# A change to a kernel

A Trainium2 kernel in Tile for eight cores. Each change is traced through the code before it is run; then its result is given, and at the end why.

## The inputs

From the reference program:

~~~python
kernel_name = 'mk_hybrid_d1_jaxref_r8_95f911'
~~~

The reference program's inputs, by name, type and shape, before any split over the cores:

~~~text
L0_attn_a_x: bfloat16 [2, 1024, 128]
L0_attn_a_W_kv_down: bfloat16 [128, 128]
L0_attn_a_W_k_up: bfloat16 [128, 128]
L0_attn_a_W_v_up: bfloat16 [128, 128]
L0_attn_a_W_q: bfloat16 [128, 128]
L0_attn_a_W_q_rope: bfloat16 [128, 32]
L0_attn_a_W_k_rope: bfloat16 [128, 32]
L0_attn_a_W_o: bfloat16 [128, 128]
L0_attn_b_qkv_weights: bfloat16 [128, 384]
L0_ffn_router_w: bfloat16 [8, 128]
L0_ffn_w1: bfloat16 [8, 128, 512]
L0_ffn_b1: bfloat16 [8, 512]
L0_ffn_w2: bfloat16 [8, 512, 128]
L0_ffn_b2: bfloat16 [8, 128]
~~~

## The kernel

This version passes the check below.

~~~python
import numpy as np
import ml_dtypes
from concourse import mybir
import concourse.bass as bass
BF = mybir.dt.bfloat16
F32 = mybir.dt.float32
AF = mybir.ActivationFunctionType
ALU = mybir.AluOpType
AX = mybir.AxisListType
EPS = 1e-5
CAP = 257
GROUPS = [list(range(8))]
def input_shard_spec():
    return {"L0_attn_a_x": ("core_a", None, None)}
def _bf(a):
    return np.ascontiguousarray(np.asarray(a, dtype=np.float32).astype(ml_dtypes.bfloat16))
def _constants():
    p = np.arange(128)
    ident = np.eye(128)
    s2 = np.zeros((128, 128))
    for a in range(2):
        for b in range(2):
            for r in range(32):
                s2[64 + 32 * a + r, 64 + 32 * b + r] = 1
    mid = np.eye(128) - 1.0 / 128
    blk = (p[:, None] // 64 == p[None, :] // 64) * 1.0
    hma = np.where(p[:, None] < 64, (p[:, None] // 8 == np.arange(8)[None, :]), 1.0)
    hmb = (p[:, None] % 16 == np.arange(16)[None, :]) * 1.0
    cst = np.concatenate([ident, s2, mid, blk, hma, hmb], axis=1)
    inv = 1.0 / 10000.0 ** (np.arange(0, 32, 2, dtype=np.float32) / 32)
    inv = inv.astype(np.float32)
    f = np.concatenate([inv, inv])
    def table(t, head):
        ang = (t.astype(np.float32)[None, :] * f[:, None]).astype(np.float32)
        return np.concatenate([np.full((64, len(t)), head), np.cos(ang), np.sin(ang)], axis=0)
    kt = table(np.arange(1024), 1.0)
    m = np.arange(256)
    per_core, causal = [], []
    for c in range(4):
        t = 128 * (m // 32) + 4 * (m % 32) + c
        causal.append(np.concatenate([(np.arange(1024)[None, :] <= t[128 * a:128 * a + 128][:, None]) * 1.0 for a in range(2)], axis=1))
        mask = (p[:, None] <= 4 * np.arange(32)[None, :] + c) * 1.0
        pick = (p[:, None] < 16) * (p[:, None] % 8 == 2 * c + p[None, :] // 64) * 1.0
        own = (p[:, None] == 4 * np.arange(32)[None, :] + c) * 1.0
        per_core.append(np.concatenate([table(t, 0.0), mask, pick, own], axis=1))
    j = p % 64
    q = 1.0 / 64
    cf = np.stack([j * q, j * q**2 - q, -q + 0 * j, j * q**3 - q**2, -q**2 + 0 * j,
                   (p < 64) * q**3, (p >= 64) * q**3, (p == 0) * 1.0, (p == 64) * 1.0,
                   np.full(128, EPS), np.full(128, -0.5)] + [np.full(128, -0.5)] * 5, axis=1)
    return _bf(cst), _bf(kt), _bf(np.stack(per_core)), _bf(np.stack(causal)), np.ascontiguousarray(cf.astype(np.float32))
def kernel(tc, ins, outs):
    nc = tc.nc
    x = ins["L0_attn_a_x"]
    out = outs[0]
    cst_np, kt_np, pc_np, ca_np, cf_np = _constants()
    cst_d = nc.inline_tensor(cst_np, name="cst")
    kt_d = nc.inline_tensor(kt_np, name="ktab")
    pc_d = nc.inline_tensor(pc_np, name="percore")
    ca_d = nc.inline_tensor(ca_np, name="causal")
    cf_d = nc.inline_tensor(cf_np, name="cf")
    pid = nc.partition_id()
    c = pid % 4
    r0 = (pid // 4) * 4
    with tc.sbuf_pool(name="sb", bufs=1) as sb, \
            tc.sbuf_pool(name="wk", bufs=2) as wk, \
            tc.psum_pool(name="big", bufs=6) as big, \
            tc.psum_pool(name="sm", bufs=2) as sm, \
            tc.manual_schedule():
        def t(shape, dt, name):
            return sb.tile(shape, dt, name=name)
        def w(shape, dt, name, bufs=2):
            return wk.tile(shape, dt, name=name, bufs=bufs)
        def ps(shape, dt=F32):
            return sm.tile(shape, dt, name="ps")
        def psbig(shape, dt=F32):
            return big.tile(shape, dt, name="pb")
        early = [True]
        def ph(shape, dt=F32):
            return psbig(shape, dt) if early[0] else ps(shape, dt)
        V, A, P, PE = nc.vector, nc.scalar, nc.gpsimd, nc.tensor
        xb = t([128, 8, 128], BF, "xb")
        xv = x[0].rearrange("(a p) d -> p a d", p=128)
        cst = t([128, 536], BF, "cst_s")
        wd = t([128, 128], BF, "wd")
        fr = t([128, 320], BF, "fr")
        wq = t([128, 160], BF, "wq")
        kt = t([128, 1024], BF, "kt")
        pc = t([128, 448], BF, "pc")
        cf = t([128, 16], F32, "cf")
        nc.sync.dma_start(out=xb[:, 0:4, :], in_=xv[:, 0:4, :])
        A.dma_start(out=wd[:], in_=ins["L0_attn_a_W_kv_down"][:, :])
        A.dma_start(out=cst[:], in_=cst_d[:, :])
        zer = t([128, 512], BF, "zer")
        V.memset(zer[:], 0.0)
        epst = t([128, 1], F32, "epst")
        V.memset(epst[:], EPS)
        dum = t([128, 1], F32, "dum")
        P.dma_start(out=wq[:, 0:128], in_=ins["L0_attn_a_W_q"][:, :])
        P.dma_start(out=wq[:, 128:160], in_=ins["L0_attn_a_W_q_rope"][:, :])
        A.dma_start(out=fr[:, 0:128], in_=ins["L0_attn_a_W_k_up"][:, :])
        A.activation(out=dum[:], in_=epst[:], func=AF.Sqrt)
        A.dma_start(out=fr[:, 128:160], in_=ins["L0_attn_a_W_k_rope"][:, :])
        A.dma_start(out=fr[:, 192:320], in_=ins["L0_attn_a_W_v_up"][:, :])
        nc.sync.dma_start(out=xb[:, 4:8, :], in_=xv[:, 4:8, :])
        nc.sync.dma_start(out=pc[:], in_=pc_d[bass.ds(c, 1), :, :].rearrange("o p f -> p (o f)"))
        nc.sync.dma_start(out=kt[:, 0:512], in_=kt_d[:, 0:512])
        nc.sync.dma_start(out=kt[:, 512:1024], in_=kt_d[:, 512:1024])
        nc.sync.dma_start(out=cf[:], in_=cf_d[:, :])
        wo = t([128, 128], BF, "wo")
        nc.sync.dma_start(out=wo[:], in_=ins["L0_attn_a_W_o"][:, :])
        rw = t([8, 128], BF, "rw")
        nc.sync.dma_start(out=rw[:], in_=ins["L0_ffn_router_w"][:, :])
        w1 = t([128, 8, 512], BF, "w1")
        w1b = t([127, 8, 512], BF, "w1b")
        w1d = ins["L0_ffn_w1"]
        nc.sync.dma_start(out=w1[0:127, :, :], in_=w1d[:, 0:127, :].rearrange("e d h -> d e h"))
        nc.sync.dma_start(out=w1[127:128, :, :], in_=ins["L0_ffn_b1"][:, :].unsqueeze(0))
        nc.sync.dma_start(out=w1b[:], in_=w1d[:, 127:128, :].rearrange("e o h -> o e h").broadcast_to([127, 8, 512]))
        wqkv = t([128, 384], BF, "wqkv")
        nc.sync.dma_start(out=wqkv[:], in_=ins["L0_attn_b_qkv_weights"][:, :])
        tril = t([128, 2, 1024], BF, "tril")
        nc.sync.dma_start(out=tril[:], in_=ca_d[bass.ds(c, 1), :, :].rearrange("o p (a f) -> p (o a) f", a=2))
        w2 = t([128, 8, 4, 128], BF, "w2")
        nc.sync.dma_start(out=w2[:], in_=ins["L0_ffn_w2"][:, :, :].rearrange("e (k p) d -> p e k d", k=4))
        b2 = t([1, 8, 128], BF, "b2")
        nc.sync.dma_start(out=b2[:], in_=ins["L0_ffn_b2"][:, :].unsqueeze(0))
        ident, s2, mid, blk = (cst[:, 128 * i:128 * i + 128] for i in range(4))
        hmas, hmbs = cst[:, 512:520], cst[:, 520:536]
        mask, pick, own = pc[:, 256:288], pc[0:16, 288:416], pc[:, 416:448]
        wqa = t([128, 2, 128], BF, "wqa")
        wqr = t([128, 128], BF, "wqr")
        P.memset(wqa[:], 0.0)
        P.memset(wqr[:], 0.0)
        va = t([128, 8, 16, 9], BF, "va")
        P.memset(va[:, :, :, 8:9], 1.0)
        hma = t([128, 8, 128], BF, "hma")
        hmb = t([128, 16, 128], BF, "hmb")
        ones = t([128, 128], BF, "ones")
        identf = t([128, 128], F32, "identf")
        onesf = t([128, 128], F32, "onesf")
        pt = [t([128, 4, 16, 128], BF, "pt0"), t([128, 8, 16, 128], BF, "pt1")]
        zf = [t([128, 128], BF, f"zf{i}") for i in range(2)]
        nh = t([128, 4], F32, "nh")
        V.memset(nh[:], -0.5)
        def rstd(mv, n, name):
            ve = w([128, n], F32, "ve" + name)
            V.tensor_scalar_add(ve[:], mv[:, :, 1], EPS)
            r = w([128, n], F32, "rs" + name)
            P.tensor_tensor(r[:], ve[:], nh[:, 0:n], ALU.pow)
            return r
        def stats(srcs, name):
            n = len(srcs)
            st = w([128, n, 6], F32, "st" + name)
            mv = w([128, n, 2], F32, "mv" + name)
            for a, s in enumerate(srcs):
                V.bn_stats(st[:, a, :], s)
            for a in range(n):
                V.bn_aggr(mv[:, a, :], st[:, a, :])
            return mv
        warm = psbig([128, 512])
        def fill(n, dst=None):
            for _ in range(n):
                PE.matmul((warm if dst is None else dst)[:], lhsT=zer[:, 0:128], rhs=zer[:], start=True, stop=True)
        fill(6)
        tp = ps([128, 128], BF)
        PE.transpose(tp[:], wd[:], ident)
        wdT = t([128, 128], BF, "wdT")
        A.copy(wdT[:], tp[:])
        P.tensor_copy(wqr[:, 64:96], wq[:, 128:160])
        P.tensor_copy(wqr[:, 112:128], wq[:, 128:144])
        P.tensor_copy(wqa[:, :, 0:64], wq[:, 0:128].rearrange("p (g f) -> p g f", g=2))
        P.tensor_copy(hma[:], hmas.unsqueeze(2).broadcast_to([128, 8, 128]))
        V.tensor_scalar_mul(wqr[:, 96:112], wq[:, 144:160], -1.0)
        mv0 = stats([xb[:, a, :] for a in range(4)], "x0")
        sd = w([128, 4], F32, "sd")
        A.activation(out=sd[:], in_=mv0[:, :, 1], func=AF.Sqrt, bias=epst[:])
        r0_ = w([128, 4], F32, "r0_")
        V.reciprocal(r0_[:], sd[:])
        P.tensor_scalar_mul(fr[:, 160:176], fr[:, 144:160], -1.0)
        P.tensor_copy(fr[:, 176:192], fr[:, 128:144])
        A.activation(out=dum[:], in_=sd[:, 0:1], func=AF.Exp)
        fill(5)
        fp = ps([128, 320])
        PE.matmul(fp[:], lhsT=wdT[:], rhs=fr[:], start=True, stop=True)
        wka = t([128, 2, 128], BF, "wka")
        wva = t([128, 128], BF, "wva")
        A.copy(wka[:, :, 0:64], fp[:, 0:128].rearrange("p (g f) -> p g f", g=2))
        A.copy(wka[:, :, 64:128], fp[:, 128:192].unsqueeze(1).broadcast_to([128, 2, 64]))
        A.copy(wva[:], fp[:, 192:320])
        ztA = t([128, 1024], BF, "ztA")
        ka = t([128, 2, 1024], BF, "ka")
        zo = t([128, 2, 128], BF, "zo")
        qa = [t([128, 2, 8, 128], BF, f"qa{i}") for i in range(2)]
        zz = [t([128, 4, 128], BF, f"zz{q}") for q in range(2)]
        def z_norm(q, mv, r, a, eng):
            eng.tensor_scalar(zz[q][:, a, :], xb[:, 4 * q + a, :], mv[:, a, 0:1], r[:, a:a + 1], ALU.subtract, ALU.mult)
        def own_z(hf, eng_copy):
            tz = ph([128, 128])
            for i in range(4):
                PE.matmul(tz[:, 32 * i:32 * i + 32], lhsT=zz[hf][:, i, :], rhs=own, start=(i == 0), stop=(i == 3), skip_group_check=True)
            eng_copy(zo[:, hf, :], tz[:])
        def q_proj(hf):
            qp = ps([128, 128])
            PE.matmul(qp[:], lhsT=wqr[:], rhs=zo[:, hf, :], start=True, stop=True)
            pr = w([128, 128], BF, "pr")
            V.tensor_mul(pr[:], qp[:], pc[:, 128 * hf:128 * hf + 128])
            return pr
        def q_sum(hf, pr, eng_copy):
            qp2 = ps([128, 2, 128])
            for g in range(2):
                PE.matmul(qp2[:, g, :], lhsT=wqa[:, g, :], rhs=zo[:, hf, :], start=(g == 0), stop=False, skip_group_check=True)
            for g in range(2):
                PE.matmul(qp2[:, g, :], lhsT=s2, rhs=pr[:], start=False, stop=True, skip_group_check=True)
            qb = w([128, 2, 128], BF, "qb")
            eng_copy(qb[:], qp2[:])
            return qb
        def q_expand(hf, qb, u, g=None):
            for gg in (range(2) if g is None else (g,)):
                V.tensor_mul(qa[hf][:, gg, :, 64 * u:64 * u + 64], qb[:, gg, 64 * u:64 * u + 64].unsqueeze(1).broadcast_to([128, 8, 64]), hma[:, :, 0:64])
        def k_first():
            kp = ph([128, 2, 128])
            for g in range(2):
                PE.matmul(kp[:, g, :], lhsT=wka[:, g, :], rhs=ztA[:, 0:128], start=True, stop=True)
            V.tensor_mul(ka[:, :, 0:128], kp[:], kt[:, 0:128].unsqueeze(1).broadcast_to([128, 2, 128]))
        def k_rest(g):
            kp = ph([128, 384])
            PE.matmul(kp[:], lhsT=wka[:, g, :], rhs=ztA[:, 128:512], start=True, stop=True)
            V.tensor_mul(ka[:, g, 128:512], kp[:], kt[:, 128:512])
        def z_trans(q, eng_copy):
            tz = ps([128, 4, 128], BF)
            for a in range(4):
                PE.transpose(tz[:, a, :], zz[q][:, a, :], ident)
            eng_copy(ztA[:, 512 * q:512 * q + 512], tz[:].rearrange("p a f -> p (a f)"))
        def k_proj(q, g):
            kp = ph([128, 512])
            PE.matmul(kp[:], lhsT=wka[:, g, :], rhs=ztA[:, 512 * q:512 * q + 512], start=True, stop=True)
            V.tensor_mul(ka[:, g, 512 * q:512 * q + 512], kp[:], kt[:, 512 * q:512 * q + 512])
        def v_proj(q, eng_copy):
            vp = ph([128, 4, 128])
            for a in range(4):
                J = 4 * q + a
                PE.matmul(vp[:, a, :], lhsT=ztA[:, 128 * J:128 * J + 128], rhs=wva[:], start=True, stop=True)
            eng_copy(va[:, 4 * q:4 * q + 4, :, 0:8], vp[:].rearrange("p a (h f) -> p a h f", h=16))
        def drain(*gens):
            live = list(gens)
            while live:
                live = [g for g in live if next(g, StopIteration) is not StopIteration]
        fill(3)
        for a in range(4):
            z_norm(0, mv0, r0_, a, V)
        z_trans(0, A.copy)
        own_z(0, A.copy)
        mv1 = stats([xb[:, 4 + a, :] for a in range(4)], "x1")
        r1_ = rstd(mv1, 4, "x")
        fill(1)
        pr = q_proj(0)
        fill(1)
        qb = q_sum(0, pr, A.copy)
        fill(1)
        k_first()
        fill(3)
        q_expand(0, qb, 0)
        q_expand(0, qb, 1)
        for a in range(4):
            z_norm(1, mv1, r1_, a, V)
        k_rest(0)
        def pool_fills():
            for J, n in ((1, 32), (2, 64), (3, 96)):
                P.memset(pt[0][:, J, :, 0:n], 0.0)
            P.memset(ones[:], 1.0)
            P.memset(onesf[:], 1.0)
            for J, n in ((1, 32), (2, 64), (3, 96)):
                P.memset(pt[1][:, J + 4, :, 0:n], 0.0)
            for i in range(2):
                P.memset(zf[i][:, 127:128], 1.0)
        pool_fills()
        wqb = t([128, 128], BF, "wqb")
        wkb = t([128, 8, 2, 32], BF, "wkb")
        def pool_late():
            P.tensor_copy(identf[:], ident)
            P.tensor_copy(hmb[:], hmbs.unsqueeze(2).broadcast_to([128, 16, 128]))
            P.tensor_copy(wqb[:].rearrange("d (b h) -> d b h", b=8), wqkv[:, 0:128].rearrange("d (h b) -> d b h", b=8))
            P.memset(wkb[:], 0.0)
            for par in range(2):
                P.tensor_copy(wkb[:, :, par, 16 * par:16 * par + 16], wqkv[:, 128:256].rearrange("d (h j) -> d j h", j=8))
        early[0] = False
        class Attn:
            def __init__(self, k_lhsT, q_rhs, scale, pre=None):
                self.k, self.q, self.scale, self.pre = k_lhsT, q_rhs, scale, pre
                self.units = []
                for hf in range(2):
                    b = 4 * hf
                    tri = [("p", b, 0), ("p", b, 2), ("p", b + 1, 2), ("s", b + 1, b + 3), ("p", b + 2, 2)]
                    full = [("p", J, il) for J in range(b) for il in (0, 2)]
                    done = [[], [b], [], [b + 1], [b + 2, b + 3]] + [[J] if il else [] for _, J, il in full]
                    for (kind, J, o), d in zip(tri + full, done):
                        if kind == "p":
                            msk = [(J, o)] if J == b + o else []
                            self.units.append((hf, ("p", J, o, 0), [], []))
                            self.units.append((hf, ("p", J, o, 1), msk, d))
                        else:
                            self.units.append((hf, ("s", J, J - b, 0), [(J, J - b)], []))
                            self.units.append((hf, ("s", o, o - b, 0), [(o, o - b)], d))
                self.acc = [None, None]
                self.bank = [None, None]
                self.n = [0, 0]
            def front(self, idx):
                hf, (kind, J, o, g), _, _ = self.units[idx]
                P_ = pt[hf]
                if kind == "p":
                    s = psbig([128, 8, 64])
                    PE.matmul(s[:], lhsT=self.k(g, J), rhs=self.q(hf, g, 32 * o, 64), start=True, stop=True)
                    A.activation(out=P_[:, J, 8 * g:8 * g + 8, 32 * o:32 * o + 64], in_=s[:], func=AF.Exp, scale=self.scale)
                else:
                    s = psbig([128, 16, 32])
                    for g in range(2):
                        PE.matmul(s[:, 8 * g:8 * g + 8, :], lhsT=self.k(g, J), rhs=self.q(hf, g, 32 * o, 32), start=True, stop=True)
                    A.activation(out=P_[:, J, :, 32 * o:32 * o + 32], in_=s[:], func=AF.Exp, scale=self.scale)
            def domask(self, idx):
                hf, _, msk, _ = self.units[idx]
                for JJ, il in msk:
                    sl = pt[hf][:, JJ, :, 32 * il:32 * il + 32]
                    V.tensor_mul(sl, sl, mask.unsqueeze(1).broadcast_to([128, 16, 32]))
            def back(self, idx):
                hf, _, _, dn = self.units[idx]
                nJ = 4 if hf == 0 else 8
                for J in dn:
                    if self.acc[hf] is None:
                        self.bank[hf] = ph([128, 512])
                        self.acc[hf] = self.bank[hf][:, 0:144].rearrange("p (h f) -> p h f", h=16)
                    acc = self.acc[hf]
                    first = self.n[hf] == 0
                    self.n[hf] += 1
                    for h in range(16):
                        PE.matmul(acc[:, h, :], lhsT=pt[hf][:, J, h, :], rhs=va[:, J, h, :], start=(first and h == 0), stop=(self.n[hf] == nJ), skip_group_check=True)
                return self.n[hf] == nJ and dn
            def run(self, sides, post):
                N = len(self.units)
                self.av = 0
                for idx in range(N):
                    self.front(idx)
                    if idx > 1:
                        self.domask(idx - 2)
                    if idx % 2:
                        sides[:] = [g for g in sides if next(g, StopIteration) is not StopIteration]
                    lag = 6 if idx < 20 else 4 if idx < 28 else 3
                    while self.av <= idx - lag:
                        if self.back(self.av):
                            sides.append(post(0))
                        self.av += 1
                drain(*sides)
        rT = t([128, 8], BF, "rT")
        rawT = t([128, 128], BF, "rawT")
        xr = [t([128, 128], F32, f"xr{i}") for i in range(2)]
        x2 = [t([128, 128], F32, f"x2{i}") for i in range(2)]
        def router_weights():
            tpr = ps([128, 8], BF)
            PE.transpose(tpr[:], rw[:], ident[0:8, 0:8])
            rT0 = t([128, 8], BF, "rT0")
            V.tensor_copy(rT0[:], tpr[:])
            yield
            rp2 = ps([128, 8])
            PE.matmul(rp2[:], lhsT=mid, rhs=rT0[:], start=True, stop=True)
            V.tensor_scalar_mul(rT[:], rp2[:], 0.5)
            yield
        def w1_prep():
            for e in range(8):
                V.tensor_sub(w1[0:127, e], w1[0:127, e], w1b[:, e])
                yield
        base_e = t([128, 1], F32, "base_e")
        V.memset(base_e[:], float(np.e))
        fl = t([1, 4], mybir.dt.int32, "fl")
        GE = (mybir.EngineType.PE, mybir.EngineType.DVE, mybir.EngineType.Pool, mybir.EngineType.SP, mybir.EngineType.Activation)
        def guard_start(rec):
            ok = w([128, 16], F32, "ok")
            V.tensor_scalar(ok[:], rec[:], 1e-25, None, ALU.is_ge)
            okb = w([128, 16], BF, "okb")
            V.scalar_tensor_tensor(okb[:], rec[:], 1e15, ok[:], ALU.is_le, ALU.mult)
            return okb
        def guard_count(okb):
            cn = ps([128, 16])
            PE.matmul(cn[:], lhsT=ones[:], rhs=okb[:], start=True, stop=True)
            return cn
        def guard_end(cn, slot):
            cs = w([1, 1], F32, "cs")
            V.tensor_reduce(cs[:], cn[0:1, :], axis=AX.X, op=ALU.add)
            V.tensor_scalar(fl[0:1, slot:slot + 1], cs[:], 2047.5, None, ALU.is_lt)
        def guarded(slot, body):
            flag = nc.values_load(fl[0:1, slot:slot + 1], engines=GE, min_val=0, max_val=1, skip_runtime_bounds_check_because="a comparison's 0 or 1")
            with tc.If(flag > 0, preferred_fallthrough_block=False):
                body()
        fb_s = t([128, 1024], F32, "fb_s")
        fb_n = t([128, 1024], F32, "fb_n")
        fb_p = t([128, 1024], BF, "fb_p")
        fb_t = t([128, 8, 128], BF, "fb_t")
        fb_m = t([128, 4], F32, "fb_m")
        def safe_attention(bank, hf, q_of, k_of, nheads, v_of, ob_of, scale, neg):
            n = 4 + 4 * hf
            L = 128 * n
            with tc.For_i(0, nheads, iteration_sync="staggered") as h:
                for u in range(n // 4):
                    cols = slice(512 * u, 512 * u + 512)
                    PE.matmul(bank[:], lhsT=q_of(h), rhs=k_of(cols), start=True, stop=True)
                    V.scalar_tensor_tensor(fb_s[:, cols], bank[:], scale, tril[:, hf, cols], ALU.mult, ALU.mult)
                    V.tensor_scalar(fb_n[:, cols], tril[:, hf, cols], neg, -neg, ALU.mult, ALU.add)
                    V.tensor_add(fb_s[:, cols], fb_s[:, cols], fb_n[:, cols])
                V.tensor_reduce(fb_m[:, 0:1], fb_s[:, 0:L], axis=AX.X, op=ALU.max)
                V.tensor_scalar(fb_s[:, 0:L], fb_s[:, 0:L], fb_m[:, 0:1], -200.0, ALU.subtract, ALU.max)
                P.tensor_tensor(fb_n[:, 0:L], base_e[:].broadcast_to([128, L]), fb_s[:, 0:L], ALU.pow)
                V.tensor_copy(fb_p[:, 0:L], fb_n[:, 0:L])
                V.tensor_reduce(fb_m[:, 1:2], fb_p[:, 0:L], axis=AX.X, op=ALU.add)
                V.reciprocal(fb_m[:, 2:3], fb_m[:, 1:2])
                for u in range(n // 4):
                    for J in range(4):
                        PE.matmul(bank[:, 128 * J:128 * J + 128], lhsT=fb_p[:, 128 * (4 * u + J):128 * (4 * u + J) + 128], rhs=ident, start=True, stop=True)
                    V.tensor_copy(fb_t[:, 4 * u:4 * u + 4], bank[:].rearrange("p (j q) -> p j q", j=4))
                for J in range(n):
                    PE.matmul(bank[:, 0:8], lhsT=fb_t[:, J, :], rhs=v_of(J, h), start=(J == 0), stop=(J == n - 1))
                V.tensor_scalar_mul(ob_of(h), bank[:, 0:8], fb_m[:, 2:3])
        def mm_(shape):
            return ps(shape)[:]
        class Moe:
            def __init__(self, tag):
                self.tag = tag
                self.zT = [t([128, 128], BF, f"zT{tag}{i}") for i in range(2)]
                self.hl = [t([128, 16], BF, f"hl{tag}{i}") for i in range(2)]
                self.sc = t([128, 2, 8], F32, "sc" + tag)
                self.mv = t([128, 1, 2], F32, "mv" + tag)
                self.r = t([128, 1], F32, "r" + tag)
                self.SCT = [t([16, 8, 128], BF, f"SCT{tag}{i}") for i in range(2)]
                self.s0 = t([128, 512], F32, "s0" + tag)
                self.y = [None, None]
                self.bc = [None, None]
            def norm(self, hf, src, sfx=""):
                st = w([128, 6], F32, "stm" + sfx)
                V.bn_stats(st[:], src[:])
                V.bn_aggr(self.mv[:, 0, :], st[:])
                ve = w([128, 1], F32, "vem" + sfx)
                V.tensor_scalar_add(ve[:], self.mv[:, :, 1], EPS)
                P.tensor_tensor(self.r[:], ve[:], nh[:, 0:1], ALU.pow)
            def chain(self, hf, src, mm, slot=None, rec=None, sfx=""):
                mv, r = self.mv, self.r
                lp = mm([128, 8])
                PE.matmul(lp, lhsT=rawT[:], rhs=rT[:], start=True, stop=True)
                nm = w([128, 1], F32, "nm" + sfx)
                V.tensor_reduce(nm[:], lp, axis=AX.X, op=ALU.max, negate=True)
                nr = w([128, 1], F32, "nr" + sfx)
                V.tensor_mul(nr[:], nm[:], r[:])
                th = w([128, 8], F32, "th" + sfx)
                A.activation(out=th[:], in_=lp, func=AF.Tanh, bias=nr[:], scale=r[:, 0:1])
                V.tensor_scalar(zf[hf][:, 0:127], src[:, 0:127], mv[:, 0, 0:1], r[:, 0:1], ALU.subtract, ALU.mult)
                if slot is not None:
                    okb = guard_start(rec)
                yield
                if hf == 0:
                    yield
                if slot is not None:
                    cn = guard_count(okb)
                V.tensor_scalar(th[:], th[:], -1.0, 1.0, ALU.mult, ALU.add)
                V.reciprocal(th[:], th[:])
                ex = w([128, 8], F32, "ex" + sfx)
                sm_ = w([128, 1], F32, "sm_" + sfx)
                e2 = w([128, 8], F32, "e2" + sfx)
                V.tensor_scalar(e2[:], th[:], 2.0, -8.0, ALU.mult, ALU.add, accum_out=sm_[:])
                V.tensor_scalar(ex[:], th[:], 2.0, -1.0, ALU.mult, ALU.add)
                V.reciprocal(sm_[:], sm_[:])
                hl = self.hl[hf]
                V.tensor_scalar_mul(hl[:, 0:8], ex[:], sm_[:, 0:1])
                V.scalar_tensor_tensor(hl[:, 8:16], ex[:], sm_[:, 0:1], hl[:, 0:8], ALU.mult, ALU.subtract)
                if slot is not None:
                    guard_end(cn, slot)
            def operand(self, hf, mm):
                tz = mm([128, 128])
                PE.matmul(tz, lhsT=zf[hf][:], rhs=ident, start=True, stop=True, skip_group_check=True)
                V.tensor_copy(self.zT[hf][:], tz)
            def send(self, hf):
                hl = self.hl[hf]
                tl = ps([16, 128], BF)
                PE.transpose(tl[:], hl[:], ident)
                hT = w([16, 128], BF, "hT")
                V.tensor_copy(hT[:], tl[:])
                with tc.collective(replica_groups=GROUPS, shared_outs=[self.SCT[hf][:]], sems=1) as cc:
                    inc = cc.remote_dma_broadcast_einops(self.SCT[hf][:], hT[:], remote_sem=cc.sems[0], repeat="R p f -> S p R f")
                    cc.wait_inc(cc.sems[0], inc, acquire=[self.SCT[hf][:]])
                V.tensor_add(self.sc[:, hf, :], hl[:, 0:8], hl[:, 8:16])
            def spread(self, hf):
                bc = ps([128, 4, 128])
                PE.matmul(bc[:], lhsT=pick, rhs=self.SCT[hf][:, bass.ds(r0, 4), :], start=True, stop=True)
                if hf == 0:
                    V.tensor_copy(self.s0[:], bc[:].rearrange("p a f -> p (a f)"))
                self.bc[hf] = bc
            def search(self):
                q = 1.0 / 64
                junk = w([128, 512], BF, "junk")
                junka = w([128, 512], BF, "junka")
                cand = cf[:, 0:1]
                lo = late = None
                for rnd in range(3):
                    cd = w([128, 1], F32, "cd")
                    ca = w([128, 1], F32, "ca")
                    V.tensor_scalar(junk[:], self.s0[:], cand, None, ALU.is_ge, ALU.add, accum_out=cd[:])
                    A.activation(out=junka[:], in_=self.bc[1][:].rearrange("p a f -> p (a f)"), func=AF.Sign, scale=-1.0, bias=cand, accum_out=ca[:])
                    if late is not None:
                        late()
                    yield
                    ind = w([128, 1], BF if rnd < 2 else F32, f"ind{rnd // 2}")
                    V.scalar_tensor_tensor(ind[:], cd[:], 2.0, ca[:], ALU.mult, ALU.is_gt)
                    nn = ps([128, 2])
                    if rnd < 2:
                        PE.matmul(nn[:, 0:1], lhsT=blk, rhs=ind[:], start=True, stop=True)
                        base, dec = (cf[:, 1:2], cf[:, 2:3]) if rnd == 0 else (None, None)
                        cn = w([128, 1], F32, "cn")
                        if rnd == 0:
                            V.tensor_scalar(cn[:], nn[:, 0:1], q, cf[:, 1:2], ALU.mult, ALU.add)
                            lo = w([128, 2], F32, "lo1")
                            rl = w([128, 2], F32, "rl")
                            V.tensor_scalar(lo[:, 0:1], nn[:, 0:1], q, cf[:, 2:3], ALU.mult, ALU.add)
                            def late():
                                V.tensor_add(lo[:, 1:2], lo[:, 0:1], cf[:, 3:4])
                                V.tensor_scalar_mul(rl[:], cf[:, 7:9], lo[:, 0:1])
                        else:
                            V.tensor_scalar(cn[:], nn[:, 0:1], q * q, lo[:, 1:2], ALU.mult, ALU.add)
                            lo2 = w([128, 1], F32, "lo2")
                            V.tensor_scalar(lo2[:], nn[:, 0:1], q * q, -q * q - q ** 3, ALU.mult, ALU.add)
                            lp2 = w([128, 2], F32, "lp2")
                            def late():
                                V.scalar_tensor_tensor(lp2[:], cf[:, 7:9], lo2[:, 0:1], rl[:], ALU.mult, ALU.add)
                        cand = cn[:, 0:1]
                        yield
                    else:
                        m2 = w([128, 2], BF, "m2")
                        PE.matmul(nn[:], lhsT=onesf[:], rhs=lp2[:], start=True, stop=False)
                        V.tensor_scalar_mul(m2[:], cf[:, 5:7], ind[:, 0:1])
                        PE.matmul(nn[:], lhsT=ones[:], rhs=m2[:], start=False, stop=True)
                        tr = w([128, 2], F32, "tr")
                        V.tensor_copy(tr[:], nn[:])
                        yield
                TH = w([128, 8, 2], F32, "TH")
                with tc.collective(replica_groups=GROUPS, shared_outs=[TH[:]], sems=1) as cc:
                    inc = cc.remote_dma_broadcast_einops(TH[:], tr[:], remote_sem=cc.sems[0], repeat="R p f -> S p R f")
                    cc.wait_inc(cc.sems[0], inc, acquire=[TH[:]])
                self.gate = w([128, 2, 8], F32, "gate")
                thv = TH[:, bass.ds(r0, 4), :].rearrange("p r e -> p (r e)")
                V.tensor_tensor(self.gate[:], self.sc[:], thv.unsqueeze(1).broadcast_to([128, 2, 8]), ALU.is_ge)
                V.tensor_mul(self.gate[:], self.gate[:], self.sc[:])
                yield
            def ffn(self, hf):
                gs = {}
                self.y[hf] = [None, None]
                def first(e):
                    h = psbig([128, 4, 128])
                    for k in range(4):
                        PE.matmul(h[:, k, :], lhsT=w1[:, e, 128 * k:128 * k + 128], rhs=self.zT[hf][:], start=True, stop=True)
                    gs[e] = w([128, 4, 128], BF, "g", bufs=4)
                    A.activation(out=gs[e][:], in_=h[:], func=AF.Gelu)
                def second(e):
                    q = e // 4
                    if self.y[hf][q] is None:
                        self.y[hf][q] = psbig([128, 4, 128])
                        PE.matmul(self.y[hf][q][:], lhsT=ones[0:1, :], rhs=b2[:, 4 * q:4 * q + 4, :], start=True, stop=False, skip_group_check=True)
                    for k in range(4):
                        PE.matmul(self.y[hf][q][:, e % 4, :], lhsT=gs[e][:, k, :], rhs=w2[:, e, k, :], start=False, stop=(e % 4 == 3 and k == 3), skip_group_check=True)
                for e in range(8):
                    first(e)
                    if e > 1:
                        second(e - 2)
                    if e:
                        yield
                second(6)
                yield
                second(7)
                yield
            def residual(self):
                self.sum = [ps([128, 128]) for _ in range(2)]
                for hf in range(2):
                    PE.matmul(self.sum[hf][:], lhsT=identf[:], rhs=xr[hf][:], start=True, stop=False)
            def scale(self, hf, split):
                tm = w([128, 4, 128], BF, "tma")
                for e in range(split, 8):
                    A.activation(out=tm[:, e - 4, :], in_=self.y[hf][1][:, e - 4, :], func=AF.Copy, scale=self.gate[:, hf, e:e + 1])
                return tm
            def combine(self, hf, tma, split):
                tm = w([128, 5, 128], BF, "tm")
                V.tensor_mul(tm[:, 0:4, :], self.y[hf][0][:], self.gate[:, hf, 0:4].unsqueeze(2).broadcast_to([128, 4, 128]))
                for e in range(4, split):
                    V.tensor_scalar_mul(tm[:, e, :], self.y[hf][1][:, e - 4, :], self.gate[:, hf, e:e + 1])
                rows = [tm[:, e, :] for e in range(split)] + [tma[:, e - 4, :] for e in range(split, 8)]
                for n, row in enumerate(rows):
                    PE.matmul(self.sum[hf][:], lhsT=ident, rhs=row, start=False, stop=(n == 7))
        def layer(att, sides, normalize, fall, tag, fillers, spot):
            moe = Moe(tag)
            base = 0 if tag == "a" else 2
            def post(hf):
                rec = w([128, 16], F32, "rec")
                V.reciprocal(rec[:], att.acc[hf][:, :, 8])
                if hf == 0:
                    yield from normalize(hf, att.acc[hf], rec, moe, base)
                    yield
                    moe.operand(0, mm_)
                    return
                for k, _ in enumerate(normalize(hf, att.acc[hf], rec, moe, None)):
                    if k == 0:
                        cn = guard_count(guard_start(rec))
                    if k == 1:
                        guard_end(cn, base + 1)
                    if k == spot:
                        moe.spread(0)
                        guarded(base + 1, redo)
                    yield
            def redo(hf=1):
                bank = psbig([128, 512])
                fall(hf, bank)
                moe.norm(hf, xr[hf], "f")
                if hf == 0:
                    drain(moe.chain(hf, xr[hf], lambda shape: bank[:, 256:256 + shape[1]], sfx="f"))
                    moe.operand(0, lambda shape: bank[:, 256:256 + shape[1]])
            att.run(sides, post)
            A.activation(out=dum[:], in_=epst[:], func=AF.Gelu)
            guarded(base, lambda: redo(0))
            for idx in range(len(att.units) - 2, len(att.units)):
                att.domask(idx)
            f0 = moe.ffn(0)
            next(f0)
            for k in range(att.av, len(att.units)):
                for _ in range(6):
                    PE.matmul(att.bank[1][:, 0:144], lhsT=zer[:, 0:128], rhs=zer[:, 0:144], start=False, stop=False, skip_group_check=True)
                att.back(k)
            p1 = post(1)
            f1 = moe.ffn(1)
            ff = [f0, f1]
            def more():
                for f in ff:
                    if next(f, StopIteration) is not StopIteration:
                        return
            for k, n in enumerate(fillers):
                next(p1, None)
                if k == 0:
                    moe.send(0)
                for _ in range(n):
                    more()
            drain(p1)
            moe.send(1)
            moe.operand(1, mm_)
            for _ in range(3):
                more()
            moe.spread(1)
            se = moe.search()
            for _ in range(3):
                next(se)
                more()
                next(se)
                more()
            drain(f0, f1)
            A.activation(out=dum[:], in_=epst[:], func=AF.Exp)
            drain(se)
            return moe
        SCA = 1.0 / float(np.sqrt(40.0))
        attA = Attn(lambda g, J: ka[:, g, 128 * J:128 * J + 128], lambda hf, g, lo_, n: qa[hf][:, g, :, lo_:lo_ + n], SCA)
        obs = [t([128, 16, 8], BF, f"ob{i}") for i in range(2)]
        oTs = [t([128, 128], BF, f"oT{i}") for i in range(2)]
        def project(hf, x1, part=(0, 1)):
            for i in range(4 if 0 in part else 0):
                PE.matmul(x1[32 * i:32 * i + 32, 0:128], lhsT=own, rhs=xb[:, 4 * hf + i, :], start=True, stop=False, skip_group_check=True)
            if 1 not in part:
                return
            PE.matmul(x1[:, 0:128], lhsT=oTs[hf][:], rhs=wo[:], start=False, stop=True, skip_group_check=True)
            for i in range(4):
                PE.matmul(x1[:, 128 + 32 * i:160 + 32 * i], lhsT=xb[:, 4 * hf + i, :], rhs=own, start=(i == 0), stop=False, skip_group_check=True)
            PE.matmul(x1[:, 128:256], lhsT=wo[:], rhs=oTs[hf][:], start=False, stop=True, skip_group_check=True)
            V.tensor_copy(xr[hf][:], x1[:, 0:128])
        def normA(hf, acc, rec, moe, slot):
            V.tensor_mul(obs[hf][:], acc[:, :, 0:8], rec[:].unsqueeze(2).broadcast_to([128, 16, 8]))
            yield
            to = ps([128, 128], BF)
            PE.transpose(to[:], obs[hf][:].rearrange("p h f -> p (h f)"), ident)
            V.tensor_copy(oTs[hf][:], to[:])
            yield
            x1 = ps([128, 256])
            project(hf, x1[:])
            moe.norm(hf, xr[hf])
            V.tensor_copy(rawT[:], x1[:, 128:256])
            yield
            yield from moe.chain(hf, xr[hf], mm_, slot, rec)
        def fallA(hf, bank):
            for g in range(2):
                safe_attention(
                    bank, hf, lambda h: qa[hf][:, g, bass.ds(h, 1), :].rearrange("p o q -> p (o q)"),
                    lambda cols: ka[:, g, cols], 8,
                    lambda J, h: va[:, J, bass.ds(h + 8 * g, 1), 0:8].rearrange("p o f -> p (o f)"),
                    lambda h: obs[hf][:, bass.ds(h + 8 * g, 1), :].rearrange("p o f -> p (o f)"), SCA, 1e30)
            PE.matmul(bank[:, 0:128], lhsT=obs[hf][:].rearrange("p h f -> p (h f)"), rhs=ident, start=True, stop=True)
            V.tensor_copy(oTs[hf][:], bank[:, 0:128])
            project(hf, bank)
            V.tensor_copy(rawT[:], bank[:, 128:256])
        def startup_rest():
            k_rest(1)
            v_proj(0, A.copy)
            z_trans(1, A.copy)
            own_z(1, V.tensor_copy)
            yield
            pr1 = q_proj(1)
            k_proj(1, 0)
            yield
            qb1 = q_sum(1, pr1, V.tensor_copy)
            k_proj(1, 1)
            yield
            q_expand(1, qb1, 0)
            v_proj(1, A.copy)
            yield
            q_expand(1, qb1, 1)
            yield
            pool_late()
            yield from router_weights()
            yield from w1_prep()
        moeA = layer(attA, [startup_rest()], normA, fallA, "a", (1, 1, 1, 1, 2), 2)
        qB = [t([128, 16, 128], BF, f"qB{i}") for i in range(2)]
        zB = t([128, 1024], BF, "zB")
        zbt = [t([128, 128], BF, f"zbt{i}") for i in range(2)]
        zall = [t([128, 8, 128], BF, f"zall{i}") for i in range(2)]
        def to_b():
            moeA.residual()
            wt = psbig([128, 512])
            fill(6, wt)
            splits = (4, 4)
            tma = [moeA.scale(hf, splits[hf]) for hf in range(2)]
            for hf in range(2):
                moeA.combine(hf, tma[hf], splits[hf])
            fill(3, wt)
            sm2, r, mv = moeA.sum, [None, None], [None, None]
            for hf in range(2):
                mv[hf] = stats([sm2[hf][:]], f"b{hf}")
                r[hf] = rstd(mv[hf], 1, f"b{hf}")
                A.copy(x2[hf][:], sm2[hf][:])
            fill(2, wt)
            with tc.collective(replica_groups=GROUPS, shared_outs=[zall[0][:], zall[1][:]], sems=2) as cc:
                inc = []
                for hf in range(2):
                    zb = w([128, 128], BF, "zb")
                    V.tensor_scalar(zb[:], sm2[hf][:], mv[hf][:, 0, 0:1], r[hf][:, 0:1], ALU.subtract, ALU.mult)
                    tz = psbig([128, 128], BF)
                    PE.transpose(tz[:], zb[:], ident)
                    V.tensor_copy(zbt[hf][:], tz[:])
                    inc.append(cc.remote_dma_broadcast_einops(zall[hf][:], zbt[hf][:], remote_sem=cc.sems[hf], repeat="R p f -> S p R f"))
                for hf in range(2):
                    cc.wait_inc(cc.sems[hf], inc[hf], acquire=[zall[hf][:]])
            q_b(0)
            fill(6, wt)
        def q_b(hf):
            qp = ps([128, 128])
            PE.matmul(qp[:], lhsT=wqb[:], rhs=zbt[hf][:], start=True, stop=True)
            qb = w([128, 128], BF, "qbB")
            A.copy(qb[:], qp[:])
            V.tensor_mul(qB[hf][:], qb[:].unsqueeze(1).broadcast_to([128, 16, 128]), hmb[:])
        to_b()
        zsel = t([128, 4, 256], BF, "zsel")
        kB = t([128, 8, 128], BF, "kB")
        kp0 = ps([128, 128])
        for hf in range(2):
            V.tensor_copy(zsel[:, :, 128 * hf:128 * hf + 128], zall[hf][:, bass.ds(r0, 4), :])
            zv = zsel[:, :, 128 * hf:128 * hf + 128].rearrange("d c (j u) -> d c u j", u=2)
            for b in range(8):
                PE.matmul(kp0[32 * (b // 2):32 * (b // 2) + 32, 64 * hf:64 * hf + 64], lhsT=wkb[:, 0, b % 2, :], rhs=zv[:, b % 4, b // 4, :], start=(b % 2 == 0), stop=(b % 2 == 1), skip_group_check=True)
        A.copy(kB[:, 0, :], kp0[:])
        zBv = zB[:].rearrange("d (m c) -> d c m", c=4)
        for hf in range(2):
            P.tensor_copy(zBv[:, :, 128 * hf:128 * hf + 128], zsel[:, :, 128 * hf:128 * hf + 128])
        zh = zsel[:].rearrange("d c (j u) -> d c u j", u=2)
        def k_b(J, eng_copy):
            kp = ps([128, 128])
            for b in range(8):
                PE.matmul(kp[32 * (b // 2):32 * (b // 2) + 32, :], lhsT=wkb[:, J, b % 2, :], rhs=zh[:, b % 4, b // 4, :], start=(b % 2 == 0), stop=(b % 2 == 1), skip_group_check=True)
            eng_copy(kB[:, J, :], kp[:])
        def v_b(q, eng_copy):
            vp = ps([128, 4, 128])
            for a in range(4):
                J = 4 * q + a
                PE.matmul(vp[:, a, :], lhsT=zB[:, 128 * J:128 * J + 128], rhs=wqkv[:, 256:384], start=True, stop=True)
            eng_copy(va[:, 4 * q:4 * q + 4, :, 0:8], vp[:].rearrange("p a (h f) -> p a h f", h=16))
        def rest_b():
            k_b(1, V.tensor_copy)
            yield
            v_b(0, V.tensor_copy)
            yield
            k_b(2, V.tensor_copy)
            k_b(3, V.tensor_copy)
            yield
            q_b1()
            k_b(4, V.tensor_copy)
            yield
            k_b(5, V.tensor_copy)
            k_b(6, V.tensor_copy)
            yield
            k_b(7, V.tensor_copy)
            v_b(1, V.tensor_copy)
            yield
        def q_b1():
            qp = ps([128, 128])
            PE.matmul(qp[:], lhsT=wqb[:], rhs=zbt[1][:], start=True, stop=True)
            qb = w([128, 128], BF, "qbB")
            V.tensor_copy(qb[:], qp[:])
            V.tensor_mul(qB[1][:], qb[:].unsqueeze(1).broadcast_to([128, 16, 128]), hmb[:])
        SCB = 1.0 / float(np.sqrt(8.0))
        attB = Attn(lambda g, J: kB[:, J, :], lambda hf, g, lo_, n: qB[hf][:, 8 * g:8 * g + 8, lo_:lo_ + n], SCB)
        ofs = [t([128, 16, 8], F32, f"of{i}") for i in range(2)]
        def add(hf):
            ofv = ofs[hf][:].rearrange("p h f -> p (h f)")
            x3b = w([128, 128], BF, "x3b")
            V.tensor_add(x3b[:], x2[hf][:], ofv)
            V.tensor_add(xr[hf][:], x2[hf][:], ofv)
            return x3b
        def normB(hf, acc, rec, moe, slot):
            V.tensor_mul(ofs[hf][:], acc[:, :, 0:8], rec[:].unsqueeze(2).broadcast_to([128, 16, 8]))
            x3b = add(hf)
            yield
            tz = ps([128, 128], BF)
            PE.transpose(tz[:], x3b[:], ident)
            moe.norm(hf, xr[hf])
            V.tensor_copy(rawT[:], tz[:])
            yield
            yield from moe.chain(hf, xr[hf], mm_, slot, rec)
        def fallB(hf, bank):
            safe_attention(
                bank, hf, lambda h: qB[hf][:, bass.ds(h, 1), :].rearrange("p o q -> p (o q)"),
                lambda cols: kB[:].rearrange("p j f -> p (j f)")[:, cols], 16,
                lambda J, h: va[:, J, bass.ds(h, 1), 0:8].rearrange("p o f -> p (o f)"),
                lambda h: ofs[hf][:, bass.ds(h, 1), :].rearrange("p o f -> p (o f)"), SCB, 1e9)
            PE.matmul(bank[:, 0:128], lhsT=add(hf)[:], rhs=ident, start=True, stop=True)
            V.tensor_copy(rawT[:], bank[:, 0:128])
        moeB = layer(attB, [rest_b()], normB, fallB, "b", (1, 1, 1, 2), 1)
        fo = [t([128, 128], BF, f"fo{i}") for i in range(2)]
        fin = [t([128, 8, 128], BF, f"fin{i}") for i in range(2)]
        moeB.residual()
        splits = (4, 4)
        tma = [moeB.scale(hf, splits[hf]) for hf in range(2)]
        for hf in range(2):
            moeB.combine(hf, tma[hf], splits[hf])
        with tc.collective(replica_groups=GROUPS, shared_outs=[fin[0][:], fin[1][:]], sems=2) as cc:
            inc = []
            for hf in range(2):
                V.tensor_copy(fo[hf][:], moeB.sum[hf][:])
                inc.append(cc.remote_dma_broadcast_einops(fin[hf][:], fo[hf][:], remote_sem=cc.sems[hf], repeat="R p f -> S p R f"))
            for hf in range(2):
                cc.wait_inc(cc.sems[hf], inc[hf], acquire=[fin[hf][:]])
        for hf in range(2):
            for b in range(2):
                dst = out[b, 512 * hf:512 * hf + 512, :].rearrange("(p c) d -> p c d", c=4)
                (nc.sync, nc.scalar)[b].dma_start(out=dst, in_=fin[hf][:, 4 * b:4 * b + 4, :])
~~~

## The check

Each version is built for the chip and then run in the instruction-level simulator with its race detector on. The run must end, and the outputs must be finite and agree with the reference within bounds. A version can fail by a data race, a semaphore race, a deadlock, NaN or inf, wrong values, a read of memory that it has not written, or a refusal by the build. The simulator fills memory that was never written with NaN and refuses most reads of bytes that still belong to an earlier tile. Tile gives a tile its slot at its first write; tiles of one tag take their slots in the order in which the code first writes them, while other ready work may be reordered; a deadlock over slots is found when the kernel is built.

## Change 1, to the kernel above

~~~diff
--- before.py
+++ after.py
@@ -616,15 +616,13 @@
                     drain(moe.chain(hf, xr[hf], lambda shape: bank[:, 256:256 + shape[1]], sfx="f"))
                     moe.operand(0, lambda shape: bank[:, 256:256 + shape[1]])
             att.run(sides, post)
+            guarded(base, lambda: redo(0))
             A.activation(out=dum[:], in_=epst[:], func=AF.Gelu)
-            guarded(base, lambda: redo(0))
             for idx in range(len(att.units) - 2, len(att.units)):
                 att.domask(idx)
             f0 = moe.ffn(0)
             next(f0)
             for k in range(att.av, len(att.units)):
-                for _ in range(6):
-                    PE.matmul(att.bank[1][:, 0:144], lhsT=zer[:, 0:128], rhs=zer[:, 0:144], start=False, stop=False, skip_group_check=True)
                 att.back(k)
             p1 = post(1)
             f1 = moe.ffn(1)
@@ -637,13 +635,12 @@
                 next(p1, None)
                 if k == 0:
                     moe.send(0)
+                if k == len(fillers) - 1:
+                    drain(p1)
+                    moe.send(1)
+                    moe.operand(1, mm_)
                 for _ in range(n):
                     more()
-            drain(p1)
-            moe.send(1)
-            moe.operand(1, mm_)
-            for _ in range(3):
-                more()
             moe.spread(1)
             se = moe.search()
             for _ in range(3):
@@ -713,7 +710,7 @@
             pool_late()
             yield from router_weights()
             yield from w1_prep()
-        moeA = layer(attA, [startup_rest()], normA, fallA, "a", (1, 1, 1, 1, 2), 2)
+        moeA = layer(attA, [startup_rest()], normA, fallA, "a", (1, 1, 3, 2, 4), 2)
         qB = [t([128, 16, 128], BF, f"qB{i}") for i in range(2)]
         zB = t([128, 1024], BF, "zB")
         zbt = [t([128, 128], BF, f"zbt{i}") for i in range(2)]
@@ -827,7 +824,7 @@
                 lambda h: ofs[hf][:, bass.ds(h, 1), :].rearrange("p o f -> p (o f)"), SCB, 1e9)
             PE.matmul(bank[:, 0:128], lhsT=add(hf)[:], rhs=ident, start=True, stop=True)
             V.tensor_copy(rawT[:], bank[:, 0:128])
-        moeB = layer(attB, [rest_b()], normB, fallB, "b", (1, 1, 1, 2), 1)
+        moeB = layer(attB, [rest_b()], normB, fallB, "b", (2, 2, 2, 4), 1)
         fo = [t([128, 128], BF, f"fo{i}") for i in range(2)]
         fin = [t([128, 8, 128], BF, f"fin{i}") for i in range(2)]
         moeB.residual()
~~~

### Trace

1. The hunks in order.
 (a) In `layer`, `guarded(base, lambda: redo(0))` now precedes the dummy `A.activation(out=dum[:], in_=epst[:], func=AF.Gelu)`. This touches `dum`, `fl`, and one `pb` bank inside the If.
 (b) The six zero matmuls into `att.bank[1][:, 0:144]` before each tail `att.back(k)` are gone. This touches a `ps` bank.
 (c) `drain(p1)`, `moe.send(1)` and `moe.operand(1, mm_)` move into the last filler trip, ahead of its `more()` calls, and the separate three `more()` calls go. This touches `ps`, `SCT[1]`, `zT[1]`, and the `pb` and `g` order.
 (d) The layer A fillers become (1, 1, 3, 2, 4).
 (e) The layer B fillers become (2, 2, 2, 4).

2. Hunk (a): does the If depend on the dummy Gelu? `dum` is written from `epst`, which `V.memset(epst[:], EPS)` fills at the start, and no instruction uses `dum` as data. The flag is read from `fl[0:1, base]`, written by `guard_end(cn, slot)` at the end of `chain` for half 0. `att.run` ends with `drain(*sides)`, which finishes `post(0)`, so the flag exists before the If in either order. The body uses Tanh and the later FFN uses Gelu. The Trainium skill's ScalarE page warns that a function missing from the active set gives silent garbage, and says a back-end pass puts a load before every activation that needs one. Moving the dummy changes only when a load occurs.

3. Does the body of `redo(0)` meet a different state? It takes `psbig([128, 512])`. The score tiles before it all have their Exp reader already issued. The dummy owns no PSUM. Same state as before, so the slot is obtainable.

4. Hunk (b): did the zero matmuls carry a value or set a bit? Their operands are both `zer`, memset to 0.0, so each product is 0. They used `start=False` on `att.bank[1]`. The bank must already be started for this to be a pure add: half 1's first `back` uses `start=(first and h == 0)`. That call issues in `att.run`, because `att.bank[1]` had to be non-None for the removed lines to trace. The first matmul of J clears the bank's bits. The other heads of that first J write their own columns with bits clear, overwrite and set them. All 144 columns are set by the end of that J, so later `back` calls accumulate with no help from the zero matmuls.

5. Did the removed matmuls stand in for a wait? They read `zer` and wrote the same bank as `back`, on the same engine. The read of `pt[hf][:, J, h, :]` in `back` carries its own dependency on the Exp and on `domask`, which still runs for the last two units ahead of the loop. The reader `V.reciprocal(rec[:], att.acc[hf][:, :, 8])` depends on the final `back`. No wait is lost.

6. Hunk (c): can the FFN of half 1 read `zT[1]` before it is written? `ffn` yields for e = 1..7 (7), then once after `second(6)` and once after `second(7)`: 9 yields. `next(f0)` uses one, leaving 8; `f1` has 9. `more()` moves to `f1` only at the ninth call.
 Layer A: trips k = 0..3 make 1 + 1 + 3 + 2 = 7 calls, all in `f0`. At k = 4 `moe.operand(1, mm_)` comes first, then 4 calls: the eighth is `f0`'s last, and three go to `f1`.
 Layer B: k = 0..2 make 6 calls. At k = 3 the operand comes first, then calls 7 and 8 in `f0` and two in `f1`.
 So `V.tensor_copy(self.zT[hf][:], tz)` always precedes `first(0)` of `f1`.

7. Is `p1` finished when `operand(1)` and `send(1)` run? `normA` yields at k = 0, 1, 2 and `chain` for half 1 yields once: four yields. The fifth `next(p1, None)` ends the generator, and that is the last trip (5 fillers). `normB` yields twice and `chain` once: three, with the fourth `next` ending it at the last of 4 trips. `drain(p1)` then finds nothing. `zf[1]` and `hl[1]` are written by then.

8. Does `spread(0)` still follow `send(0)`? `send(0)` is at trip k = 0 and `spread(0)` runs at `spot`, the third `next` in A and the second in B. Order unchanged.

9. The `ps` tag has 2 slots. `more()` takes only `psbig` tiles and `g` tiles. The `ps` first writes are still `cn`, `tl` of `send(0)`, `to` (in B `tz`), and so on to `tl` of `send(1)`, the operand's `tz`, `bc[1]`, then `nn`. The sequence is the old one, so no new cycle can form. `bc[1]` holds one slot through three search rounds and the `nn` tiles use the other, each read before the next is written.

10. The `pb` tag has 6 slots. Long holders are `y[0][0]`, `y[0][1]`, `y[1][0]`, `y[1][1]`, at most four, leaving two for `h`. Each `h` is released by its Gelu, issued right after it in `first`. The extra user is `bank` in `guarded(base + 1, redo)`. In A it comes after 2 calls, as before. In B it now comes after 2 calls instead of 1: `y[0][0]` is held, and h0..h3 have their Gelus issued. Holder plus bank makes two lasting tiles, so slots exist. `wt` comes only in `to_b`, after the search; `warm` was last written in startup.

11. The `g` tag has 4 slots. At `first(e)` the live tiles are e, e-1 and e-2, because `second(e - 2)` follows at once: three. `f0` ends with `second(7)` before `f1` starts, so the halves do not mix.

12. The tail: A makes 7 + 4 + 6 = 17 calls, exactly 8 + 9, so `drain(f0, f1)` has no work to issue. B makes 6 + 4 + 6 = 16 and `drain` issues the last `second(7)`. Both `y[1]` banks are complete before `residual`, `scale` and `combine`.

13. Collectives: `send(0)`, `send(1)`, the `TH` exchange and the later ones keep their order, and each waits its own `cc.sems[0]` through `wait_inc`. Only FFN work between them moved, identically on all cores. The `cc` internals are not printed.

14. Weighing: no fault was found. The riskiest new access is `f1`'s read of `zT[1]` inside the last filler trip, closed by `moe.operand(1, mm_)` placed before `for _ in range(n): more()` with at least one step of `f0` still left. The second is the B-layer If bank after one more FFN step, closed by the six-slot count. The change is a reordering of independent work plus removal of zero additions, and the forecast is a pass.

Verdict before the run: it passes the check (chance of passing: 92 in 100).

### Result

The version passed the check.

## Why change 1 passed

A near version read memory that it had not written, or went out of bounds:

~~~text
concourse.bass_interp.WorkerFailure: Worker process crashed during simulation: 1 (exit code 1), 2 (exit code 1), 3 (exit code 1), 4 (exit code 1), 5 (exit code 1), 6 (exit code 1), 7 (exit code 1), 8 (exit code 1)
Worker 1 raised RuntimeError: Attempt to read data for sbuf tensor zTa1_324 (id: 78) accessed memory that's uninitialized
(The other workers' errors are in this exception's `raised`, and on stderr.)
~~~

From that version to this one:

~~~diff
--- before.py
+++ after.py
@@ -636,11 +636,10 @@
                 if k == 0:
                     moe.send(0)
+                if k == len(fillers) - 1:
+                    drain(p1)
+                    moe.send(1)
+                    moe.operand(1, mm_)
                 for _ in range(n):
                     more()
-            drain(p1)
-            moe.send(1)
-            moe.operand(1, mm_)
-            for _ in range(3):
-                more()
             moe.spread(1)
             se = moe.search()
@@ -712,5 +711,5 @@
             yield from router_weights()
             yield from w1_prep()
-        moeA = layer(attA, [startup_rest()], normA, fallA, "a", (1, 1, 3, 2, 2), 2)
+        moeA = layer(attA, [startup_rest()], normA, fallA, "a", (1, 1, 3, 2, 4), 2)
         qB = [t([128, 16, 128], BF, f"qB{i}") for i in range(2)]
         zB = t([128, 1024], BF, "zB")
@@ -826,5 +825,5 @@
             PE.matmul(bank[:, 0:128], lhsT=add(hf)[:], rhs=ident, start=True, stop=True)
             V.tensor_copy(rawT[:], bank[:, 0:128])
-        moeB = layer(attB, [rest_b()], normB, fallB, "b", (2, 2, 2, 2), 1)
+        moeB = layer(attB, [rest_b()], normB, fallB, "b", (2, 2, 2, 4), 1)
         fo = [t([128, 128], BF, f"fo{i}") for i in range(2)]
         fin = [t([128, 8, 128], BF, f"fin{i}") for i in range(2)]
~~~

The rule comes from the code: `zT[1]` must be written by `moe.operand(1, mm_)` before `f1` issues its first matmul on it.

`ffn` yields nine times, and `next(f0)` takes one, so `more()` has eight calls in `f0` and the ninth starts `f1`. Layer A is the tighter place: with its fillers (1, 1, 3, 2, 4), trips 0 to 3 already make 7 of the eight calls in `f0`. On the last trip `if k == len(fillers) - 1:` runs `moe.operand(1, mm_)` first; only then come calls 8 to 11, and the ninth reads a written `zT[1]`.

The near version kept `moe.operand(1, mm_)` after the loop with fillers (1, 1, 3, 2, 2), which sum to 9. Its ninth call ran `first(0)` of `f1` with `rhs=self.zT[hf][:]` still unwritten. The message names the tensor, `zTa1`, and an uninitialized read. Layer B of that version summed to 8, one short of `f1`.

The kernel before the change had the operand after the loop too, protected by its sums of 6 in layer A and 5 in layer B. The removed zero matmuls added 0 to columns that the first `back` of half 1 had started.

On a chip. No chip run of this version is shown, and a pass in the simulator leaves that open.

The trace in hindsight. Step 6 decided it: the eight remaining `f0` calls, with the operand placed ahead of the ninth, recount correctly for both layers.

Step 13 is false where it says of all the collectives, "the later ones" included, "each waits its own `cc.sems[0]`": the `zall` and `fin` collectives have `sems=2` and wait `cc.sems[hf]`. In this kernel's calls `wait_inc` itself also executes nothing; later accesses to the buffers in `acquire=` wait. The conclusion stands, since the order of the collectives is unchanged.

Step 13 also leaves the unprinted `cc` internals open. The pass shows that the slot counts of steps 9 to 11 give no deadlock when this version is built.

To carry over. When filler counts that step a chain of generators are raised, count the yields to find the call at which the next generator starts, and check that its operand is written before that call.
